# A change to a kernel

A Trainium2 kernel in Tile for eight cores. Each change is traced through the code before it is run; then its result is given, and at the end why.

## The inputs

From the reference program:

~~~python
kernel_name = 'mk_adaln_d1_jaxref_r8_0b6c38'
~~~

The reference program's inputs, by name, type and shape, before any split over the cores:

~~~text
L0_attn_x: bfloat16 [8, 512, 256]
L0_attn_W_Q: bfloat16 [16, 128, 256]
L0_attn_W_K: bfloat16 [16, 128, 256]
L0_attn_W_V: bfloat16 [16, 128, 256]
L0_attn_W_O: bfloat16 [16, 256, 128]
L0_ffn_Wg: bfloat16 [256, 8]
L0_ffn_bg: bfloat16 [8]
L0_ffn_Wgate: bfloat16 [6, 256, 128]
L0_ffn_bgate: bfloat16 [6, 128]
L0_ffn_Wup: bfloat16 [6, 256, 128]
L0_ffn_bup: bfloat16 [6, 128]
L0_ffn_Wdown: bfloat16 [6, 128, 256]
L0_ffn_bdown: bfloat16 [6, 256]
L0_ffn_Ws_up: bfloat16 [256, 256]
L0_ffn_bs_up: bfloat16 [256]
L0_ffn_Ws_down: bfloat16 [256, 256]
L0_ffn_bs_down: bfloat16 [256]
L0_c: bfloat16 [8, 256]
L0_wmod: bfloat16 [256, 1536]
~~~

## The kernel

This version passes the check below.

~~~python
import math
import concourse.bass as bass
import concourse.tile as tile
from concourse import mybir
from concourse.libnrt import ArmIdentity, get_dma_mask_from_physical
F32 = mybir.dt.float32
BF = mybir.dt.bfloat16
ACT = mybir.ActivationFunctionType
ALU = mybir.AluOpType
AX = mybir.AxisListType
POOL = mybir.EngineType.Pool
NH, DH, D, S = 16, 128, 256, 512
NT = 4
TS = ((0, 1, 2), (3,))
NE, H = 6, 128
SCALE = 1.0 / math.sqrt(DH)
EPS = 1e-5
def input_shard_spec():
    b = ("core_a", "core_b", "hbm")
    return {"L0_attn_x": (b, None, None), "L0_c": (b, None)}
def kernel(tc: tile.TileContext, ins: dict, outs: list) -> None:
    nc = tc.nc
    out = outs[0]
    x = ins["L0_attn_x"]
    with (
        tc.sbuf_pool(name="const", bufs=1) as cst,
        tc.sbuf_pool(name="work", bufs=3) as wk,
        tc.psum_pool(name="ps", bufs=8) as ps,
    ):
        xs = cst.tile([128, NT, D], BF, name="xs")
        rows = cst.tile([14, 128], BF, name="rows")
        wmod = cst.tile([128, 2, 6 * D], BF, name="wmod")
        WT = cst.tile([128, 3, 2, NH, 128], BF, name="WT")
        WoT = cst.tile([128, NH, D], BF, name="WoT")
        wg = cst.tile([128, 2, 8], BF, name="wg")
        bg = cst.tile([128, 8], BF, name="bg")
        wga = cst.tile([128, 2, NE, H], BF, name="wga")
        wup = cst.tile([128, 2, NE, H], BF, name="wup")
        wsu = cst.tile([128, 2, 2 * H], BF, name="wsu")
        wdn = cst.tile([128, NE + 2, D], BF, name="wdn")
        bdn = cst.tile([128, D], BF, name="bdn")
        xr = x[0].rearrange("(t p) d -> p t d", p=128)
        cT = cst.tile([128, 2], BF, name="cT")
        nc.sync.dma_start(out=xs[:, 0:2, :], in_=xr[:, 0:2, :])
        nc.scalar.dma_start(out=xs[:, 2:4, :], in_=xr[:, 2:4, :])
        nc.sync.dma_start(out=cT[:], in_=ins["L0_c"][0].rearrange("(k p) -> p k", p=128))
        wmr = ins["L0_wmod"].rearrange("(k p) n -> p k n", p=128)
        def load_t(name, a, b):
            w = ins["L0_attn_" + name][a:b].rearrange("h r c -> (h r) c")
            if name == "W_O":
                dst = WoT[:, a:b, :].rearrange("p h d -> p (h d)")[:, None, :]
            else:
                dst = WT[:, ("W_Q", "W_K", "W_V").index(name), :, a:b, :].rearrange("p k h e -> p k (h e)")
            nc.sync.dma_start_transpose(out=dst, in_=w)
        nc.sync.dma_start(out=wmod[:, :, 0:2 * D], in_=wmr[:, :, 0:2 * D])
        for a, b in ((0, 2), (2, 4)):
            for name in ("W_Q", "W_K", "W_V"):
                load_t(name, a, b)
        nc.sync.dma_start(out=wmod[:, :, 2 * D:], in_=wmr[:, :, 2 * D:])
        for a, b in ((4, 8), (8, 16)):
            for name in ("W_Q", "W_K", "W_V"):
                load_t(name, a, b)
        load_t("W_O", 0, 8)
        def load_ffn(i):
            if i == 0:
                nc.sync.dma_start(out=rows[0:6, :], in_=ins["L0_ffn_bgate"][:, :])
                nc.sync.dma_start(out=rows[6:12, :], in_=ins["L0_ffn_bup"][:, :])
                nc.sync.dma_start(out=rows[12:14, :], in_=ins["L0_ffn_bs_up"][:].rearrange("(a b) -> a b", a=2))
                nc.sync.dma_start(out=bdn[0:6, :], in_=ins["L0_ffn_bdown"][:, :])
                nc.sync.dma_start(out=bdn[6:7, :], in_=ins["L0_ffn_bs_down"][None, :])
            elif i == 1:
                nc.sync.dma_start(out=wdn[:, 0:NE], in_=ins["L0_ffn_Wdown"].rearrange("n p d -> p n d"))
                nc.sync.dma_start(out=wdn[:, NE:], in_=ins["L0_ffn_Ws_down"].rearrange("(n p) d -> p n d", p=128))
            elif i == 2:
                nc.sync.dma_start(out=wg[:], in_=ins["L0_ffn_Wg"].rearrange("(k p) n -> p k n", p=128))
                nc.sync.dma_start(out=bg[0:1, :], in_=ins["L0_ffn_bg"][None, :])
                nc.sync.dma_start(out=wsu[:], in_=ins["L0_ffn_Ws_up"].rearrange("(k p) n -> p k n", p=128))
            else:
                k = i - 3
                for w, name in ((wga, "L0_ffn_Wgate"), (wup, "L0_ffn_Wup")):
                    nc.sync.dma_start(out=w[:, k], in_=ins[name].rearrange("n (k p) h -> k p n h", p=128)[k])
        ident = cst.tile([128, 128], BF, name="ident")
        nc.gpsimd.memset(ident[:], 1.0)
        nc.gpsimd.affine_select(ident[:], ident[:], [[1, 128]], ALU.is_equal, 0.0, base=0, channel_multiplier=-1)
        mhalf = cst.tile([128, NT], F32, name="mhalf")
        nc.gpsimd.memset(mhalf[:], -0.5)
        nc.gpsimd.memset(bdn[:], 0.0)
        nc.gpsimd.memset(bg[:], 0.0)
        ones = cst.tile([128, 128], BF, name="ones")
        nc.vector.memset(ones[:], 1.0)
        shift = cst.tile([128, 1], F32, name="shift")
        nc.vector.memset(shift[:], -18.0)
        V = cst.tile([128, NT, NH, 130], BF, name="V")
        sel = cst.tile([128, NE, 128], BF, name="sel")
        def ln_stats(src, tiles, name, side=lambda i: None):
            n = len(tiles)
            st = wk.tile([128, n, 6], F32, name="st" + name, tag="st")
            mv = wk.tile([128, n, 2], F32, name="mv" + name, tag="mv")
            rs = wk.tile([128, n], F32, name="rs" + name, tag="rs")
            for i, t in enumerate(tiles):
                nc.vector.bn_stats(st[:, i, :], src[:, t, :])
                side(i)
            for i in range(n):
                nc.vector.bn_aggr(mv[:, i, :], st[:, i, :])
            side(n)
            nc.vector.tensor_scalar(rs[:], mv[:, :, 1], EPS, None, ALU.add)
            nc.gpsimd.tensor_tensor(rs[:], rs[:], mhalf[:, 0:n], ALU.pow)
            return mv, rs
        def ln_apply(src, tiles, dst_bf, stats):
            mv, rs = stats
            for i, t in enumerate(tiles):
                nc.vector.tensor_scalar(dst_bf[:, i, :], src[:, t, :], mv[:, i, 0:1], rs[:, i:i + 1],
                                        ALU.subtract, ALU.mult)
        sc_e = cst.tile([128, 2], F32, name="sc_e")
        sc_r = cst.tile([128, 2], F32, name="sc_r")
        sc_f = cst.tile([128, 2], F32, name="sc_f")
        scT = cst.tile([128, 2, 3], BF, name="scT")
        mod = cst.tile([128, 12], F32, name="mod")
        diag = cst.tile([128, 4, 128], BF, name="diag")
        gab = [cst.tile([128, D], BF, name=f"gab{i}") for i in range(2)]
        gb = gab[1]
        rt = cst.tile([128, 14], F32, name="rt")
        def silu_c(i):
            if i == 0:
                nc.vector.tensor_scalar(sc_e[:], sc_e[:], 1.0, None, ALU.add)
            elif i == 1:
                nc.vector.reciprocal(sc_r[:], sc_e[:])
            elif i == 2:
                nc.vector.tensor_tensor(scT[:, :, 0], cT[:], sc_r[:], ALU.mult)
        def mod_h():
            m_ps = ps.tile([128, 4], F32, name="m_psh", tag="b")
            for j in range(4):
                for k in range(2):
                    nc.tensor.matmul(m_ps[:, j:j + 1], wmod[:, k, j * 128:(j + 1) * 128], scT[:, k, 0:1],
                                     start=(k == 0), stop=(k == 1 and j < 2))
                if j >= 2:
                    nc.tensor.matmul(m_ps[:, j:j + 1], ones[0:1, :], ones[0:1, 0:1], start=False, stop=True)
            nc.vector.tensor_copy(mod[:, 0:4], m_ps[:])
        def silu_split():
            nc.vector.tensor_tensor(sc_f[:], cT[:], sc_r[:], ALU.mult)
            for i in range(3):
                if i:
                    nc.vector.tensor_copy(scT[:, :, i], sc_f[:])
                if i < 2:
                    nc.vector.tensor_tensor(sc_f[:], sc_f[:], scT[:, :, i], ALU.subtract)
        def mod_rest():
            m_ps = ps.tile([128, 8, 3], F32, name="m_psr", tag="b")
            for j in range(4, 12):
                for k in range(2):
                    c = (j if j < 6 else j + 4 if j < 8 else j - 2) * 128
                    w = wmod[:, k, c:c + 128]
                    nc.tensor.matmul(m_ps[:, j - 4, :], w, scT[:, k, :], start=(k == 0), stop=(k == 1))
            nc.vector.tensor_reduce(mod[:, 4:12], m_ps[:], AX.X, ALU.add)
            sg = cst.tile([128, 4], F32, name="gsign")
            m = mod[:, 4:8]
            nc.vector.tensor_scalar(sg[:], m, 0.0, 2.0, ALU.is_ge, ALU.mult)
            nc.vector.tensor_scalar(sg[:], sg[:], -1.0, None, ALU.add)
            nc.vector.tensor_tensor(m, m, sg[:], ALU.mult)
            nc.vector.tensor_scalar(m, m, 0.25, None, ALU.max)
            nc.vector.tensor_tensor(m, m, sg[:], ALU.mult)
            for k in range(4):
                nc.vector.tensor_scalar(diag[:, k, :], ident[:], mod[:, 4 + k:5 + k], None, ALU.mult)
            nc.vector.tensor_scalar(mod[:, 10:12], mod[:, 10:12], 1.0, None, ALU.add)
        def gate_row(i):
            g_ps = ps.tile([128, D], F32, name=f"g_ps{i}", tag="b")
            nc.tensor.matmul(g_ps[:], ones[:], diag[:, 2 * i:2 * i + 2, :].rearrange("p a b -> p (a b)"),
                             start=True, stop=True)
            nc.vector.tensor_copy(gab[i][:], g_ps[:])
        def bias_cols():
            rt_ps = ps.tile([128, 14], BF, name="rt_ps", tag="b")
            nc.tensor.transpose(rt_ps[:], rows[:], ident[0:14, 0:14])
            nc.vector.tensor_copy(rt[:], rt_ps[:])
        hn = cst.tile([128, NT, D], BF, name="hn")
        hT = cst.tile([128, 2, S], BF, name="hT")
        wdg = wdn
        bdg = bdn
        tp1 = {}
        def LN1_t(hf):
            for k in range(2):
                tp = tp1[(hf, k)] = ps.tile([128, 256], BF, name=f"tp{k}{hf}", tag="b")
                for i in range(2):
                    nc.tensor.transpose(tp[:, i * 128:(i + 1) * 128], hn[:, hf * 2 + i, k * 128:(k + 1) * 128],
                                        ident[:])
        def LN1_e(hf):
            c = slice(hf * 256, hf * 256 + 256)
            nc.scalar.activation(hT[:, 0, c], tp1[(hf, 0)][:], ACT.Identity, bias=mod[:, 0:1], scale=mod[:, 2:3])
            nc.vector.tensor_scalar(hT[:, 1, c], tp1[(hf, 1)][:], mod[:, 3:4], mod[:, 1:2], ALU.mult, ALU.add)
        QT = cst.tile([128, NH, S], BF, name="QT")
        KT = cst.tile([128, NH, S], BF, name="KT")
        zT = cst.tile([128, NH, S], BF, name="zT")
        def weights_o(h):
            nc.gpsimd.tensor_tensor(WoT[:, h:h + 2, :], WoT[:, h:h + 2, :],
                                    gab[0][:, None, :].broadcast_to([128, 2, D]), ALU.mult)
        pps = {}
        def proj_pe(h, cs):
            for m in range(2):
                if (h, m) not in pps:
                    pps[(h, m)] = ps.tile([128, S], F32, name=f"qk{h}_{m}", tag="b")
                for k in range(2):
                    nc.tensor.matmul(pps[(h, m)][:, cs], WT[:, m, k, h, :], hT[:, k, cs], start=(k == 0), stop=(k == 1))
        def proj_act(h):
            for m, dst in ((0, QT), (1, KT)):
                nc.scalar.activation(dst[:, h, :], pps.pop((h, m))[:], ACT.Copy)
        def proj(h):
            proj_pe(h, slice(0, S))
            proj_act(h)
        def projv(h):
            for t2 in range(2):
                projv_t(h, t2)
        def projv_t(h, t2):
            p_ps = ps.tile([128, 2, 2, 128], F32, name=f"v{h}_{t2}", tag="b")
            for i in range(2):
                t = t2 * 2 + i
                for k in range(2):
                    nc.tensor.matmul(p_ps[:, i], hT[:, k, t * 128:(t + 1) * 128], WT[:, 2, k, h:h + 2, :],
                                     start=(k == 0), stop=(k == 1))
            nc.vector.tensor_copy(V[:, t2 * 2:t2 * 2 + 2, h:h + 2, 0:128], p_ps[:])
        rls = cst.tile([128, NH, NT], F32, name="rls")
        pts = {}
        zs = {}
        def scores(h, half):
            q0, q1 = TS[half][0] * 128, TS[half][-1] * 128 + 128
            for bi, kts in enumerate(((0,), (1, 2)) if half == 0 else ((0, 1, 2, 3),)):
                n = sum(q1 - max(q0, kt * 128) for kt in kts)
                s_ps = ps.tile([128, n], F32, name=f"s{h}_{half}_{bi}", tag="b")
                P = wk.tile([128, n], BF, name=f"p{h}_{half}_{bi}", tag=f"P{n}_{bi}", bufs=4)
                off, dg = 0, []
                for kt in kts:
                    lo = max(q0, kt * 128)
                    w = q1 - lo
                    nc.tensor.matmul(s_ps[:, off:off + w], KT[:, h, kt * 128:(kt + 1) * 128], QT[:, h, lo:lo + w],
                                     start=True, stop=True)
                    for t in range(lo // 128, q1 // 128):
                        pts[(h, kt, t)] = P[:, off + t * 128 - lo:off + t * 128 - lo + 128]
                    if lo == kt * 128:
                        dg.append(off // 128)
                    off += w
                nc.scalar.activation(P[:], s_ps[:], ACT.Exp, bias=shift[:], scale=SCALE)
                d = P[:].rearrange("p (a b) -> p a b", b=128)[:, dg[0]:dg[-1] + 1:max(1, dg[-1] - dg[0]), :]
                nc.gpsimd.affine_select(d, d, [[0, len(dg)], [1, 128]], ALU.is_ge, 0.0, base=0, channel_multiplier=-1)
        def group(h, half):
            if half == 0:
                return [(h, t) for t in TS[0]], rls[:, h, 0:3], zT[:, h, 0:384]
            return [(h, 3), (h + 1, 3)], rls[:, h:h + 2, 3], zT[:, h:h + 2, 384:512]
        pvs = {}
        def pv(h, half):
            pv_pe(h, half)
            pv_dve(h, half)
        def pv_pe(h, half=1):
            items = group(h, half)[0]
            z_ps = pvs[(h, half)] = ps.tile([128, len(items), 130], F32, name=f"z{h}_{half}", tag="b")
            for i, (g, t) in enumerate(items):
                for kt in range(t + 1):
                    nc.tensor.matmul(z_ps[:, i, 0:129], pts.pop((g, kt, t)), V[:, kt, g, 0:129], start=(kt == 0),
                                     stop=(kt == t))
        def pv_dve(h, half=1):
            items, rl, _ = group(h, half)
            n, z_ps = len(items), pvs.pop((h, half))
            nc.vector.reciprocal(rl, z_ps[:, :, 128])
            z = wk.tile([128, n, 128], BF, name=f"zz{h}_{half}", tag=f"zz{half}", bufs=6)
            nc.vector.tensor_tensor(z[:], z_ps[:, :, 0:128], rl[:, :, None].broadcast_to([128, n, 128]), ALU.mult)
            if half == 0:
                nc.sync.dma_start_transpose(out=zT[:, h, 0:384].rearrange("p (a b) -> p a b", b=128),
                                            in_=z[:].rearrange("p a b -> p (a b)"))
            else:
                zs[(h, half)] = z
        def ztrans(h):
            items, _, dst = group(h, 1)
            t_ps = ps.tile([128, 2, 128], BF, name=f"zt{h}", tag="b")
            z = zs.pop((h, 1))
            for i in range(2):
                nc.tensor.transpose(t_ps[:, i, :], z[:, i, :], ident[:])
            if h < 12:
                nc.vector.tensor_copy(dst, t_ps[:])
            else:
                nc.scalar.activation(dst, t_ps[:], ACT.Copy)
        acc = {}
        def wout(h, half):
            if h == 0:
                for t in TS[half][0::2]:
                    n = min(2, TS[half][-1] + 1 - t)
                    a = ps.tile([128, n, D], F32, name=f"o{t}", tag="b")
                    for i in range(n):
                        acc[t + i] = a[:, i, :], i == 0
            for t in TS[half]:
                a, first = acc[t]
                nc.tensor.matmul(a, zT[:, h, t * 128:(t + 1) * 128], WoT[:, h, :],
                                 start=(h == 0 and first), stop=(h == NH - 1), skip_group_check=True)
            if h == NH - 1:
                for t in TS[half]:
                    nc.vector.tensor_tensor(x2[:, t, :], acc[t][0], xs[:, t, :], ALU.add)
        x2 = cst.tile([128, NT, D], F32, name="x2")
        TN = [len(t) for t in TS]
        ws = [cst.tile([128, TN[i], 8], BF, name=f"w{i}") for i in range(2)]
        for i in range(2):
            nc.vector.memset(ws[i][:], 1.0)
        h2T_ = [cst.tile([128, 2, TN[i] * 128], BF, name=f"h2T{i}") for i in range(2)]
        hid_ = [cst.tile([128, NE + 2, TN[i] * 128], BF, name=f"hid{i}") for i in range(2)]
        wT_ = [cst.tile([128, TN[i] * 128], BF, name=f"wT{i}") for i in range(2)]
        st2 = {}
        rtr = {}
        def ln2_stats(half, side=lambda i: None):
            st2[half] = ln_stats(x2, TS[half], f"2{half}", side)
        def ln2_norm(half):
            hn2 = wk.tile([128, TN[half], D], BF, name=f"hn2_{half}", tag=f"hn2{half}", bufs=1)
            ln_apply(x2, TS[half], hn2, st2[half])
            st2[half] = hn2
        def ln2_a(half):
            ln2_stats(half)
            ln2_norm(half)
        def ln2_b(half):
            hn2, h2T = st2[half], h2T_[half]
            tps = []
            for k in range(2):
                tp = ps.tile([128, TN[half] * 128], BF, name=f"tp2{half}_{k}", tag="b")
                tps.append(tp)
                for i in range(TN[half]):
                    nc.tensor.transpose(tp[:, i * 128:(i + 1) * 128], hn2[:, i, k * 128:(k + 1) * 128], ident[:])
            nc.scalar.activation(h2T[:, 0, :], tps[0][:], ACT.Identity, bias=mod[:, 8:9], scale=mod[:, 10:11])
            nc.vector.tensor_scalar(h2T[:, 1, :], tps[1][:], mod[:, 11:12], mod[:, 9:10], ALU.mult, ALU.add)
        def router_a(half):
            h2T, n = h2T_[half], TN[half]
            gt_ps = ps.tile([128, n, 8], F32, name=f"gt{half}", tag="b")
            for i in range(n):
                for k in range(2):
                    nc.tensor.matmul(gt_ps[:, i, :], h2T[:, k, i * 128:(i + 1) * 128], wg[:, k, :],
                                     start=(k == 0), stop=False)
                nc.tensor.matmul(gt_ps[:, i, :], ones[:], bg[:], start=False, stop=True)
            gl = wk.tile([128, n, 8], F32, name=f"gl{half}", tag=f"gl{half}", bufs=1)
            srt = wk.tile([128, n, 8], F32, name=f"srt{half}", tag=f"srt{half}", bufs=1)
            msk = wk.tile([128, n, 8], F32, name=f"msk{half}", tag=f"msk{half}", bufs=1)
            sm = wk.tile([128, n], F32, name=f"sm{half}", tag=f"sm{half}", bufs=1)
            for i in range(n):
                nc.vector.max(srt[:, i, :], gt_ps[:, i, :])
            nc.vector.tensor_tensor(gl[:], gt_ps[:], srt[:, :, 0:1].broadcast_to([128, n, 8]), ALU.subtract)
            nc.scalar.activation(gl[:], gl[:], ACT.Tanh, scale=0.5)
            nc.vector.tensor_tensor(msk[:], gt_ps[:], srt[:, :, 5:6].broadcast_to([128, n, 8]), ALU.is_ge)
            rtr[half] = gl, msk, sm
        def router_c(half):
            gl, msk, sm = rtr[half]
            nc.vector.scalar_tensor_tensor(msk[:], gl[:], 1.0, msk[:], ALU.add, ALU.mult)
            nc.vector.tensor_scalar(gl[:], gl[:], -1.0, 1.0, ALU.mult, ALU.add)
            nc.vector.reciprocal(gl[:], gl[:])
        def router_d(half):
            for i in range(3):
                router_e(half, i)
        def router_e(half, i):
            gl, msk, sm = rtr[half]
            if i == 0:
                nc.vector.tensor_tensor(gl[:], msk[:], gl[:], ALU.mult)
            if i == 1:
                nc.vector.tensor_reduce(sm[:], gl[:], AX.X, ALU.add)
            if i < 2:
                return
            nc.vector.reciprocal(sm[:], sm[:])
            nc.vector.tensor_tensor(ws[half][:, :, 0:6], gl[:, :, 0:6],
                                    sm[:, :, None].broadcast_to([128, TN[half], 6]), ALU.mult)
        def router_b(half):
            w_ps = ps.tile([8, TN[half] * 128], BF, name=f"wps{half}", tag="b")
            for i in range(TN[half]):
                nc.tensor.transpose(w_ps[:, i * 128:(i + 1) * 128], ws[half][:, i, :], ident[:])
            nc.scalar.activation(wT_[half][0:8, :], w_ps[:], ACT.Copy)
        y = hn
        gus = {}
        def gu_pe(half, n):
            h2T, N = h2T_[half], TN[half] * 128
            if (half, n) not in gus:
                if half == 0:
                    gus[(half, n)] = [ps.tile([128, N], F32, name=f"gu{half}_{n}_{j}", tag="b")[:] for j in range(2)]
                else:
                    t = ps.tile([128, 2, N], F32, name=f"gu{half}_{n}", tag="b")
                    gus[(half, n)] = [t[:, 0], t[:, 1]]
            for j in range(2):
                for k in range(2):
                    w = (wga, wup)[j][:, k, n, :] if n < NE else wsu[:, k, j * 128:(j + 1) * 128]
                    nc.tensor.matmul(gus[(half, n)][j], w, h2T[:, k, :], start=(k == 0), stop=(k == 1))
        def gu_act(half, n):
            hid, gu = hid_[half], gus[(half, n)]
            if n < NE:
                sg = wk.tile([128, TN[half] * 128], BF, name=f"sg{half}_{n}", tag=f"sg{half}", bufs=2)
                nc.scalar.activation(sg[:], gu[0], ACT.Silu, bias=rt[:, n:n + 1])
                gus[(half, n)] = gu, sg
            else:
                for j in range(2):
                    nc.scalar.activation(hid[:, NE + j, :], gu[j], ACT.Silu, bias=rt[:, 12 + j:13 + j])
        def gu_mm(half, n):
            gu_pe(half, n)
            gu_act(half, n)
        def gu_dve(half, n):
            if n < NE:
                gu, sg = gus.pop((half, n))
                nc.vector.scalar_tensor_tensor(hid_[half][:, n, :], gu[1], rt[:, 6 + n:7 + n], sg[:], ALU.add, ALU.mult)
        def ffn_gu(half, n):
            gu_mm(half, n)
            gu_dve(half, n)
        def ffn_w(half, n):
            m, N = (1, 3)[half], TN[half] * 128
            wb = ps.tile([128, m, N], F32, name=f"wb{half}_{n}", tag="b")
            for j in range(m):
                nc.tensor.matmul(wb[:, j], sel[:, n + j, :], wT_[half][:], start=True, stop=True)
            h = hid_[half][:, n:n + m, :]
            if half == 0 and n in (2, 3):
                nc.vector.tensor_tensor(h, h, wb[:], ALU.mult)
                return
            wbs = wk.tile([128, m, N], BF, name=f"wbs{half}_{n}", tag="wbs", bufs=3)
            nc.scalar.activation(wbs[:], wb[:], ACT.Copy)
            nc.vector.tensor_tensor(h, h, wbs[:], ALU.mult)
        def ffn_down(half, i):
            hid, wT, t = hid_[half], wT_[half], TS[half][i]
            y_ps = ps.tile([128, D], F32, name=f"y{half}_{i}", tag="b")
            order = [NE, NE + 1] + list(range(NE))
            for n in order:
                nc.tensor.matmul(y_ps[:], hid[:, n, i * 128:(i + 1) * 128], wdg[:, n, :], start=(n == NE), stop=False)
            nc.tensor.matmul(y_ps[:], wT[:, i * 128:(i + 1) * 128], bdg[:], start=False, stop=True)
            nc.vector.tensor_tensor(y[:, t, :], y_ps[:], x2[:, t, :], ALU.add)
        def last_tile(p, what):
            if "s" in what:
                scores(2 * p, 1)
                scores(2 * p + 1, 1)
            if "v" in what:
                pv(2 * p - 2, 1)
            if "z" in what and p >= 2:
                ztrans(2 * p - 4)
            for g in (2 * p - 10, 2 * p - 9) if "o" in what else ():
                wout(g, 1)
        def row_check():
            ok = wk.tile([128, 2, NH * NT], BF, name="ok", tag="ok", bufs=1)
            r = rls[:].rearrange("p a b -> p (a b)")
            nc.gpsimd.tensor_scalar(ok[:, 0], r, 1e-22, None, ALU.is_ge)
            nc.gpsimd.tensor_scalar(ok[:, 1], r, 1e22, None, ALU.is_le)
            return ok
        def row_total(ok):
            c_ps = ps.tile([1, 2 * NH * NT], F32, name="c_ps", tag="b")
            nc.tensor.matmul(c_ps[:], ones[:, 0:1], ok[:].rearrange("p a b -> p (a b)"), start=True, stop=True)
            flag = cst.tile([1, 1], mybir.dt.int32, name="flag")
            with nc.allow_low_precision("an exact integer count"):
                nc.vector.tensor_reduce(flag[:], c_ps[:], AX.X, ALU.add)
            return flag
        def safe_attention():
            nc.vector.tensor_copy(x2[:], xs[:])
            fs, fz, fo = (ps.tile([128, n], F32, name="f" + c, tag="b") for c, n in zip("szo", (S, 128, D)))
            ft = ps.tile([128, S], BF, name="ft", tag="b")
            with tc.For_i(0, NH) as h:
                hs = bass.ds(h, 1)
                for t in range(NT):
                    n = (t + 1) * 128
                    s_ps, t_ps, z_ps, o_ps = fs[:, 0:n], ft[:, 0:n], fz, fo
                    nc.tensor.matmul(s_ps, QT[:, hs, t * 128:n], KT[:, hs, 0:n], start=True, stop=True)
                    sm = wk.tile([128, S], F32, name=f"fsm{t}", tag="fsm", bufs=2)
                    nc.scalar.activation(sm[:, 0:n], s_ps, ACT.Copy, scale=SCALE)
                    nc.gpsimd.affine_select(sm[:, n - 128:n], sm[:, n - 128:n], [[-1, 128]], ALU.is_ge, -1e9, base=0,
                                            channel_multiplier=1)
                    mx = wk.tile([128, 2], F32, name=f"fmx{t}", tag="fmx", bufs=1)
                    nc.vector.tensor_reduce(mx[:, 0:1], sm[:, 0:n], AX.X, ALU.max)
                    nc.vector.tensor_scalar(sm[:, 0:n], sm[:, 0:n], mx[:, 0:1], None, ALU.subtract)
                    nc.scalar.activation(sm[:, 0:n], sm[:, 0:n], ACT.Exp, accum_out=mx[:, 1:2])
                    nc.vector.reciprocal(mx[:, 1:2], mx[:, 1:2])
                    P = wk.tile([128, S], BF, name=f"fp{t}", tag="P512_0", bufs=4)
                    nc.vector.tensor_scalar(P[:, 0:n], sm[:, 0:n], mx[:, 1:2], None, ALU.mult)
                    for kt in range(t + 1):
                        nc.tensor.transpose(t_ps[:, kt * 128:(kt + 1) * 128], P[:, kt * 128:(kt + 1) * 128], ident[:])
                    PT = wk.tile([128, S], BF, name=f"fpt{t}", tag="P512_0", bufs=4)
                    nc.vector.tensor_copy(PT[:, 0:n], t_ps)
                    for kt in range(t + 1):
                        nc.tensor.matmul(z_ps[:], V[:, kt, hs, 0:128], PT[:, kt * 128:(kt + 1) * 128],
                                         start=(kt == 0), stop=(kt == t))
                    nc.vector.tensor_copy(zT[:, hs, t * 128:n], z_ps[:])
                    nc.tensor.matmul(o_ps[:], zT[:, hs, t * 128:n], WoT[:, hs, :], start=True, stop=True)
                    nc.vector.tensor_tensor(x2[:, t, :], x2[:, t, :], o_ps[:], ALU.add)
        def redo():
            safe_attention()
            for half in range(2):
                ln2_a(half)
                ln2_b(half)
                if half == 0:
                    router_a(0)
                    router_c(0)
                    router_d(0)
                    router_b(0)
                    for n in range(4):
                        gus.pop((0, n), None)
                        ffn_gu(0, n)
                    gu_pe(0, 4)
        def prep_ffn(n):
            if n < NE + 2:
                nc.gpsimd.tensor_tensor(wdg[:, n], wdn[:, n], gb[:], ALU.mult)
            else:
                nc.gpsimd.tensor_tensor(bdg[:], bdn[:], gb[:], ALU.mult)
        gath = cst.tile([128, 7, NT, D], BF, name="gath")
        def warm(name, n, cols=256):
            d_ps = ps.tile([128, cols], F32, name="warm" + name, tag="b")
            for i in range(n):
                nc.tensor.matmul(d_ps[:].rearrange("p (a b) -> p a b", b=128), ones[:],
                                 ones[:, None, :].broadcast_to([128, cols // 128, 128]), start=True, stop=True)
        def at(f, h, *a):
            if 0 <= h < NH:
                f(h, *a)
        nc.gpsimd.memset(V[:, :, 0:2, 128:130], 1.0)
        ALL = {mybir.EngineType.PE, POOL, mybir.EngineType.SP, mybir.EngineType.DVE, mybir.EngineType.Activation}
        with tc.manual_schedule(engines=ALL):
            nc.scalar.activation(sc_e[:], cT[:], ACT.Exp, scale=-1.0)
            sta = ln_stats(xs, (0, 1), "1a", lambda i: silu_c(i - 2))
            silu_c(1)
            stb = ln_stats(xs, (2, 3), "1b", lambda i: silu_c(i + 2))
            warm("a", 18)
            mod_h()
            ln_apply(xs, (0, 1), hn, sta)
            warm("b", 3)
            LN1_t(0)
            ln_apply(xs, (2,), hn[:, 2:3, :], (stb[0][:, 0:1], stb[1][:, 0:1]))
            LN1_e(0)
            ln_apply(xs, (3,), hn[:, 3:4, :], (stb[0][:, 1:2], stb[1][:, 1:2]))
            warm("c", 3)
            proj_pe(0, slice(0, 256))
            LN1_t(1)
            LN1_e(1)
            projv_t(0, 0)
            nc.gpsimd.memset(V[:, :, 2:NH, 128:130], 1.0)
            silu_split()
        with tc.manual_schedule(engines={mybir.EngineType.PE, POOL, mybir.EngineType.SP}):
            proj_pe(0, slice(256, S))
            proj_act(0)
            projv_t(0, 1)
            proj(1)
            wos = {5: 0, 7: 2, 8: 4, 9: 6, 10: 8, 11: 10, 12: 12, 13: 14}
            wouts = {h: (h - 6,) for h in range(6, 10)} | {10: (4, 5), 11: (6, 7), 12: (8, 9)}
            wouts |= {h: (h - 3,) for h in range(13, 16)} | {17: (13,), 18: (14,), 19: (15,)}
            for h in range(NH + 4):
                at(scores, h, 0)
                if h % 2 == 1:
                    at(projv, h + 1)
                if h < NH - 1:
                    at(pv, h - 1, 0)
                at(proj, h + 2)
                for g in wouts.get(h, ()) if h != NH - 1 else ():
                    wout(g, 0)
                if h in wos:
                    weights_o(wos[h])
                if h == 1:
                    mod_rest()
                if h == 3:
                    gate_row(0)
                if h == 4:
                    load_t("W_O", 8, 16)
                if 5 <= h < 10:
                    load_ffn(h - 5)
                if h == 1:
                    nc.gpsimd.memset(sel[:], 1.0)
                if h == 3 or h == 4:
                    for w in wT_[h - 3:h - 2]:
                        nc.gpsimd.memset(w[:], 0.0)
                if h == 2:
                    nc.gpsimd.affine_select(sel[:], sel[:], [[1, NE], [0, 128]], ALU.is_equal, 0.0, base=0,
                                            channel_multiplier=-1)
                if h == 8:
                    gate_row(1)
                    bias_cols()
                if h >= NH - 1:
                    last_tile(h - NH + 1, "s")
                if h == NH - 1:
                    pv(h - 1, 0)
                    for g in wouts[h]:
                        wout(g, 0)
                if h == NH:
                    pv(NH - 1, 0)
                if h >= NH:
                    last_tile(h - NH + 1, "v" if h == NH else "vz")
                if 9 <= h < 15:
                    prep_ffn(h - 9)
                elif h >= 17:
                    prep_ffn(h - 11)
        with tc.manual_schedule(engines={mybir.EngineType.PE, POOL, mybir.EngineType.DVE, mybir.EngineType.Activation}):
            last_tile(5, "svzo")
            last_tile(6, "s")
            ln2_stats(0)
            last_tile(6, "vzo")
            last_tile(7, "s")
            nc.scalar.activation(sc_e[:], pts[(NH - 1, 3, 3)][:, 0:2], ACT.Silu)
            ln2_norm(0)
            last_tile(7, "vzo")
            pv_pe(14)
            wout(6, 1)
            wout(7, 1)
            ln2_b(0)
            pv_dve(14)
            for g in range(8, 12):
                wout(g, 1)
            last_tile(8, "z")
            router_a(0)
            gu_mm(0, 0)
            last_tile(9, "z")
            wout(12, 1)
            wout(13, 1)
            gu_mm(0, 1)
            ok = row_check()
            router_c(0)
            wout(14, 1)
            wout(15, 1)
            router_e(0, 0)
            ln2_stats(1, lambda i: router_e(0, i + 1))
            nc.gpsimd.memset(gath[:, :, 0, 0], 0.0)
            gu_dve(0, 0)
            gu_mm(0, 2)
            flag = row_total(ok)
            gu_mm(0, 3)
            ln2_norm(1)
            gu_dve(0, 1)
            router_b(0)
            gu_dve(0, 2)
            ln2_b(1)
            gu_dve(0, 3)
            gu_pe(0, 4)
        total = nc.values_load(flag[0:1, 0:1], min_val=0, max_val=256 * NH * NT,
                               skip_runtime_bounds_check_because="two tests of 128 * NH * NT rows")
        with tc.If(total != 256 * NH * NT, preferred_fallthrough_block=False):
            redo()
        with tc.manual_schedule(engines={mybir.EngineType.PE, POOL, mybir.EngineType.DVE, mybir.EngineType.Activation}):
            gu_mm(1, 0)
            router_a(1)
            gu_dve(1, 0)
            gu_act(0, 4)
            ffn_w(0, 0)
            router_c(1)
            gu_dve(0, 4)
            router_d(1)
            gu_mm(0, 5)
            ffn_w(0, 1)
            gu_dve(0, 5)
            gu_mm(0, 6)
            ffn_w(0, 2)
            ffn_w(0, 3)
            ffn_gu(1, 1)
            router_b(1)
            ffn_w(0, 4)
            ffn_gu(1, 2)
            ffn_w(0, 5)
            ffn_gu(1, 3)
            ffn_gu(1, 4)
            ffn_down(0, 0)
            ffn_gu(1, 5)
            ffn_w(1, 0)
            ffn_gu(1, 6)
            ffn_down(0, 1)
            ffn_w(1, 3)
            ffn_down(0, 2)
            ffn_down(1, 0)
        arms = [ArmIdentity(k, n=128) for k in range(128)]
        by_logical = {a.logical: a.pa for a in arms}
        pieces = [(0, 1), (1, 2), (2, 3), (3, 4)]
        with tc.collective(replica_groups=[list(range(8))], shared_outs=[gath[:]], sems=len(pieces)) as cc:
            for arm in tc.SwitchCoreId([POOL, mybir.EngineType.SP], n=128):
                r = arm.logical % 8
                base = arm.logical - r
                dst = by_logical[base]
                for (t0, t1), recv in zip(pieces, cc.sems):
                    if r == 0:
                        inc = sum(bin(get_dma_mask_from_physical(by_logical[base + k].phys, dst.phys)).count("1")
                                  for k in range(1, 8))
                        cc.wait_entry_barrier(synchronizes=[gath[:, :, t0:t1, :]])
                        cc.wait_inc(recv, inc, acquire=[gath[:, :, t0:t1, :]])
                        nc.sync.dma_start(out=out[0, t0 * 128:t1 * 128].rearrange("(t p) d -> p t d", p=128),
                                          in_=y[:, t0:t1, :])
                        for t in range(t0, t1):
                            nc.sync.dma_start(out=out[1:8, t * 128:(t + 1) * 128].rearrange("r p d -> p r d"),
                                              in_=gath[:, :, t, :])
                    else:
                        cc.remote_dma(gath[:, r - 1, t0:t1, :], y[:, t0:t1, :], remote_sem=recv, pid=dst.pnc,
                                      routing_id=dst.rid,
                                      dma_engine_mask=get_dma_mask_from_physical(arm.pa.phys, dst.phys))
~~~

## The check

Each version is built for the chip and then run in the instruction-level simulator with its race detector on. The run must end, and the outputs must be finite and agree with the reference within bounds. A version can fail by a data race, a semaphore race, a deadlock, NaN or inf, wrong values, a read of memory that it has not written, or a refusal by the build. The simulator fills memory that was never written with NaN and refuses most reads of bytes that still belong to an earlier tile. Tile gives a tile its slot at its first write; tiles of one tag take their slots in the order in which the code first writes them, while other ready work may be reordered; a deadlock over slots is found when the kernel is built.

## Change 1, to the kernel above

~~~diff
--- before.py
+++ after.py
@@ -366,23 +366,24 @@
             h2T, N = h2T_[half], TN[half] * 128
             if (half, n) not in gus:
                 if half == 0:
-                    gus[(half, n)] = [ps.tile([128, N], F32, name=f"gu{half}_{n}_{j}", tag="b")[:] for j in range(2)]
+                    gu = [ps.tile([128, N], F32, name=f"gu{half}_{n}_{j}", tag="b")[:] for j in range(2)]
                 else:
                     t = ps.tile([128, 2, N], F32, name=f"gu{half}_{n}", tag="b")
-                    gus[(half, n)] = [t[:, 0], t[:, 1]]
+                    gu = [t[:, 0], t[:, 1]]
+                gus[(half, n)] = [gu, None]
             for j in range(2):
                 for k in range(2):
                     w = (wga, wup)[j][:, k, n, :] if n < NE else wsu[:, k, j * 128:(j + 1) * 128]
-                    nc.tensor.matmul(gus[(half, n)][j], w, h2T[:, k, :], start=(k == 0), stop=(k == 1))
+                    nc.tensor.matmul(gus[(half, n)][0][j], w, h2T[:, k, :], start=(k == 0), stop=(k == 1))
         def gu_act(half, n):
-            hid, gu = hid_[half], gus[(half, n)]
+            hid, e = hid_[half], gus[(half, n)]
             if n < NE:
-                sg = wk.tile([128, TN[half] * 128], BF, name=f"sg{half}_{n}", tag=f"sg{half}", bufs=2)
-                nc.scalar.activation(sg[:], gu[0], ACT.Silu, bias=rt[:, n:n + 1])
-                gus[(half, n)] = gu, sg
+                if e[1] is None:
+                    e[1] = wk.tile([128, TN[half] * 128], BF, name=f"sg{half}_{n}", tag=f"sg{half}", bufs=4)
+                nc.scalar.activation(e[1][:], e[0][0], ACT.Silu, bias=rt[:, n:n + 1])
             else:
                 for j in range(2):
-                    nc.scalar.activation(hid[:, NE + j, :], gu[j], ACT.Silu, bias=rt[:, 12 + j:13 + j])
+                    nc.scalar.activation(hid[:, NE + j, :], e[0][j], ACT.Silu, bias=rt[:, 12 + j:13 + j])
         def gu_mm(half, n):
             gu_pe(half, n)
             gu_act(half, n)
@@ -404,7 +405,8 @@
                 return
             wbs = wk.tile([128, m, N], BF, name=f"wbs{half}_{n}", tag="wbs", bufs=3)
             nc.scalar.activation(wbs[:], wb[:], ACT.Copy)
-            nc.vector.tensor_tensor(h, h, wbs[:], ALU.mult)
+            eng = nc.gpsimd if half == 0 and n in (0, 1, 4) else nc.vector
+            eng.tensor_tensor(h, h, wbs[:], ALU.mult)
         def ffn_down(half, i):
             hid, wT, t = hid_[half], wT_[half], TS[half][i]
             y_ps = ps.tile([128, D], F32, name=f"y{half}_{i}", tag="b")
@@ -438,13 +440,13 @@
             return flag
         def safe_attention():
             nc.vector.tensor_copy(x2[:], xs[:])
-            fs, fz, fo = (ps.tile([128, n], F32, name="f" + c, tag="b") for c, n in zip("szo", (S, 128, D)))
+            fs = ps.tile([128, S], F32, name="fs", tag="b")
             ft = ps.tile([128, S], BF, name="ft", tag="b")
             with tc.For_i(0, NH) as h:
                 hs = bass.ds(h, 1)
                 for t in range(NT):
                     n = (t + 1) * 128
-                    s_ps, t_ps, z_ps, o_ps = fs[:, 0:n], ft[:, 0:n], fz, fo
+                    s_ps, t_ps, z_ps, o_ps = fs[:, 0:n], ft[:, 0:n], fs[:, 0:128], fs[:, 128:128 + D]
                     nc.tensor.matmul(s_ps, QT[:, hs, t * 128:n], KT[:, hs, 0:n], start=True, stop=True)
                     sm = wk.tile([128, S], F32, name=f"fsm{t}", tag="fsm", bufs=2)
                     nc.scalar.activation(sm[:, 0:n], s_ps, ACT.Copy, scale=SCALE)
@@ -462,11 +464,11 @@
                     PT = wk.tile([128, S], BF, name=f"fpt{t}", tag="P512_0", bufs=4)
                     nc.vector.tensor_copy(PT[:, 0:n], t_ps)
                     for kt in range(t + 1):
-                        nc.tensor.matmul(z_ps[:], V[:, kt, hs, 0:128], PT[:, kt * 128:(kt + 1) * 128],
+                        nc.tensor.matmul(z_ps, V[:, kt, hs, 0:128], PT[:, kt * 128:(kt + 1) * 128],
                                          start=(kt == 0), stop=(kt == t))
-                    nc.vector.tensor_copy(zT[:, hs, t * 128:n], z_ps[:])
-                    nc.tensor.matmul(o_ps[:], zT[:, hs, t * 128:n], WoT[:, hs, :], start=True, stop=True)
-                    nc.vector.tensor_tensor(x2[:, t, :], x2[:, t, :], o_ps[:], ALU.add)
+                    nc.vector.tensor_copy(zT[:, hs, t * 128:n], z_ps)
+                    nc.tensor.matmul(o_ps, zT[:, hs, t * 128:n], WoT[:, hs, :], start=True, stop=True)
+                    nc.vector.tensor_tensor(x2[:, t, :], x2[:, t, :], o_ps, ALU.add)
         def redo():
             safe_attention()
             for half in range(2):
@@ -477,10 +479,12 @@
                     router_c(0)
                     router_d(0)
                     router_b(0)
-                    for n in range(4):
-                        gus.pop((0, n), None)
-                        ffn_gu(0, n)
-                    gu_pe(0, 4)
+                    for n in range(5):
+                        gu_pe(0, n)
+                        if n < 4:
+                            gu_act(0, n)
+                        if n < 2:
+                            gu_dve(0, n)
         def prep_ffn(n):
             if n < NE + 2:
                 nc.gpsimd.tensor_tensor(wdg[:, n], wdn[:, n], gb[:], ALU.mult)
@@ -606,9 +610,7 @@
             ln2_norm(1)
             gu_dve(0, 1)
             router_b(0)
-            gu_dve(0, 2)
             ln2_b(1)
-            gu_dve(0, 3)
             gu_pe(0, 4)
         total = nc.values_load(flag[0:1, 0:1], min_val=0, max_val=256 * NH * NT,
                                skip_runtime_bounds_check_because="two tests of 128 * NH * NT rows")
@@ -617,23 +619,25 @@
         with tc.manual_schedule(engines={mybir.EngineType.PE, POOL, mybir.EngineType.DVE, mybir.EngineType.Activation}):
             gu_mm(1, 0)
             router_a(1)
-            gu_dve(1, 0)
             gu_act(0, 4)
+            gu_dve(0, 2)
             ffn_w(0, 0)
             router_c(1)
-            gu_dve(0, 4)
+            gu_dve(0, 3)
             router_d(1)
             gu_mm(0, 5)
             ffn_w(0, 1)
+            gu_dve(0, 4)
+            gu_mm(0, 6)
+            router_b(1)
+            ffn_w(0, 2)
             gu_dve(0, 5)
-            gu_mm(0, 6)
-            ffn_w(0, 2)
             ffn_w(0, 3)
+            gu_dve(1, 0)
+            ffn_w(0, 4)
             ffn_gu(1, 1)
-            router_b(1)
-            ffn_w(0, 4)
+            ffn_w(0, 5)
             ffn_gu(1, 2)
-            ffn_w(0, 5)
             ffn_gu(1, 3)
             ffn_gu(1, 4)
             ffn_down(0, 0)
~~~

### Trace

1. The hunks, in order.
 - `gu_pe`: an entry of `gus` becomes the list `[gu, None]`; matmuls go through `[0][j]`. Tag "b" in PSUM.
 - `gu_act`: `sg` is allocated only if `e[1] is None`; tag `sg{half}` goes from 2 to 4 slots.
 - `ffn_w`: the product for half 0, n in (0, 1, 4), moves to GpSimd.
 - `safe_attention`: `fz` and `fo` go; `z_ps` is `fs[:, 0:128]` and `o_ps` is `fs[:, 128:384]`.
 - `redo`: `gu_pe` for n = 0..4, `gu_act` for n < 4, `gu_dve` for n < 2.
 - Second block: `gu_dve(0, 2)` and `gu_dve(0, 3)` leave it for the last block.
 - Last block: `gu_dve(0, 2..5)`, `gu_dve(1, 0)`, `router_b(1)` and the `ffn_w` calls are reordered.

2. Does every `gus` access find its entry? Before the branch, `gu_mm(0, 0..3)` and `gu_pe(0, 4)` make five entries, and `gu_dve(0, 0)` and `gu_dve(0, 1)` pop two. Keys 2, 3 and 4 remain.
 In `redo`, n = 0 and 1 are absent, so fresh tiles are made, and `gu_dve` pops them again. For n = 2 and 3, `gu_pe` rewrites the old tiles and `gu_act` rewrites the old `e[1]`. For n = 4 only the matmuls run.
 After the branch the keys are again 2, 3, 4, with `e[1]` set for 2 and 3 and None for 4. `gu_act(0, 4)` fills the last before `gu_dve(0, 4)`. The unpack `gu, sg = gus.pop((half, n))` takes a two-element list. For n = 6 the else arm uses `e[0][j]`. Both the taken and untaken path therefore leave the operands of `gu_dve(0, 2)` in the same tiles, since 2 and 3 are not reallocated in the branch.

3. PSUM slots before the branch; 8 slots of tag "b". At `gu_mm(0, 3)`, `gu0_1`, `gu0_2` and `gu0_3` take at most 6, and `c_ps` one; the `o3` bank is released by the add of `wout(15, 1)`, which precedes on DVE. `gu_dve(0, 1)` releases `gu0_1`, leaving 4. `router_b(0)` takes 1 (5), `ln2_b(1)` 2 (7), `gu_pe(0, 4)` 2 (9 only if nothing is released). The `w_ps` is read by an ACT copy and the two `tp2` tiles by ACT and DVE, none waiting for `gu_pe(0, 4)`. The PE waits for one of them and continues.

4. Slots inside the branch. Since `redo` writes `gu0_2_0` and `gu0_3_0` again, those first halves stay live too: 6 held, 2 free. Do 2 suffice?
 `safe_attention` now has exactly two tiles, `fs` and `ft`, last used by the loop. Then `tp20_0` and `tp20_1` take both; ACT and DVE release them. `gt0` takes one, released by max, subtract and is_ge; `wps0` one, released by the ACT copy. `gu0_0_0` and `gu0_0_1` take two; silu releases the first, `gu_dve(0, 0)` the second, and `gu_dve(0, 0)` needs only `sg` and `rt`. `gu0_1` likewise. The n = 2, 3, 4 matmuls take no new slot. `ln2_b(1)` takes two. The largest simultaneous need is 2. The old four tiles of `safe_attention` would not fit here; the merging of `fz` and `fo` into `fs` is what makes room.

5. Does the merged bank hold up? One trip, t = 3: `s_ps` covers `fs[:, 0:512]`, 2048 bytes, one bank. The ACT copy to `sm` reads it; `P`, `PT` descend from `sm`, so the z matmuls come after that read by data dependence, and Tile tracks the overlap in the same tile. z accumulates kt = 0..3 in columns 0..127 and ends. The copy to `zT` reads it. The o matmul reads that `zT`, then writes columns 128..383 with `start=True`. The Trainium skill's PSUM page says that clears only written-bits of the bank, and z is finished and already read. The add to `x2` reads o before the next `s_ps`, by the same-tile dependence. For t = 0, `s_ps` is 128 columns; o at 128..383 is written before it is read. The operands `z_ps` and `o_ps` are already access patterns, so dropping `[:]` is consistent.

6. `sg0` slots: 4. Live at the branch are `sg0_2` and `sg0_3`; the branch needs at most two more, for `sg0_0` and `sg0_1`, whose earlier holders ended at `gu_dve(0, 0)` and `gu_dve(0, 1)`. With the former 2 slots this would have stuck. `sg0_4` is first written before `gu_dve(0, 2)` in code order. If it had to wait for that slot, would a cycle arise? DVE reaches `gu_dve(0, 2)` after the `router_a(1)` DVE operations, which need only PE results; none needs `gu_act(0, 4)`. No cycle. Growth is 2·768 + 2·256 = 2048 bytes per partition; the tiles total roughly 185 KiB, well below about 208 KiB.

7. Slots after the branch. Held 6, `gu1_0` makes 7, `gt1` 8. `wb0_0` needs a release: `gt1` goes by DVE operations that precede everything else there, or `gu0_2_1` by `gu_dve(0, 2)`. The silu results it needs were made earlier. Next, `gu0_5_0` and `gu0_5_1`: `gu0_3_1` is released by `gu_dve(0, 3)`, whose DVE predecessors, `router_c(1)` included, need only the Tanh that precedes `gu_act(0, 4)` on ACT. At `gu_mm(0, 6)` the long holders are `gu1_0`, `gu0_5_1` and at most `gu0_4_1`; room is ample. `w_ps` of `router_b(1)` and `wb0_2`, `wb0_3` follow.
 Is there a circle at `router_b(1)`? PE waits for `ws[1]` from `router_d(1)` on DVE, which lies ahead of `ffn_w(0, 2)`'s product that waits for `wb0_2` behind it on PE. One direction only. `gu1_0` held until `gu_dve(1, 0)` costs one slot throughout.

8. Are producers before consumers for each `ffn_w`? `hid` n = 0, 1 come from the second block (and from `redo`); n = 2 from `gu_dve(0, 2)`, before `ffn_w(0, 2)`; n = 3 likewise; `gu_dve(0, 4)` before `ffn_w(0, 4)`; `gu_dve(0, 5)` before `ffn_w(0, 5)`. `gu_dve(1, 0)` comes before `ffn_w(1, 0)`. `router_b(1)` still precedes `ffn_w(1, 0)`, the first reader of `wT_[1]`.

9. GpSimd products: `h` is `hid_[0][:, n:n+1, :]`, `wbs` is `[128, 1, 384]` BF in SBUF; no PSUM operand, because `wb` is first copied by ACT. The n = 2, 3 arm, which does read PSUM, returns earlier on VectorE. POOL is in the block's engine set, and `ffn_down(0, i)` reads `hid` through tracked tile accesses. The `wbs` slots, 3, are released by GpSimd or DVE in order. `prep_ffn` already multiplies BF tiles there. The product is the same elementwise multiply, into BF.

10. Weighing: no fault was met. The riskiest access is the reuse of the held PSUM tiles across the branch with 2 free slots; it is closed by `fs` serving as s, z and o and by the `gu_dve` calls for `n < 2` in `redo`. What remains is slot handling by the builder around the branch. The forecast is that the version should pass.

Verdict before the run: it passes the check (chance of passing: 83 in 100).

### Result

The version passed the check.

## Why change 1 passed

A near version deadlocked:

~~~text
concourse.bass_interp.DeadlockException: Deadlock detected!
Tile fs_1382 (needed by I-1386, BassTileLoopBlock from kernel.py::445) is waiting for a slot of tag 'b' of pool 'ps' (bufs=8); only 6 of that tag's slots are held (by gu0_2_0_1332, gu0_2_1_1333, gu0_3_0_1344, gu0_3_1_1345, gu0_4_0_1366, gu0_4_1_1367), but this control-flow block can't start until as many are free as its body uses.
If the tiles on a line above must be live at the same time, raise bufs= for their tag or give some of them another tag.
Core 0, ins I-1493, InstBNStats from kernel.py::101 deadlocked waiting for instruction I-1417, InstTensorTensor from kernel.py::471 to complete in instruction I-1493
[cut]
~~~

From that version to this one:

~~~diff
--- before.py
+++ after.py
@@ -441,5 +441,5 @@
         def safe_attention():
             nc.vector.tensor_copy(x2[:], xs[:])
-            fs, fz, fo = (ps.tile([128, n], F32, name="f" + c, tag="b") for c, n in zip("szo", (S, 128, D)))
+            fs = ps.tile([128, S], F32, name="fs", tag="b")
             ft = ps.tile([128, S], BF, name="ft", tag="b")
             with tc.For_i(0, NH) as h:
@@ -447,5 +447,5 @@
                 for t in range(NT):
                     n = (t + 1) * 128
-                    s_ps, t_ps, z_ps, o_ps = fs[:, 0:n], ft[:, 0:n], fz, fo
+                    s_ps, t_ps, z_ps, o_ps = fs[:, 0:n], ft[:, 0:n], fs[:, 0:128], fs[:, 128:128 + D]
                     nc.tensor.matmul(s_ps, QT[:, hs, t * 128:n], KT[:, hs, 0:n], start=True, stop=True)
                     sm = wk.tile([128, S], F32, name=f"fsm{t}", tag="fsm", bufs=2)
@@ -465,9 +465,9 @@
                     nc.vector.tensor_copy(PT[:, 0:n], t_ps)
                     for kt in range(t + 1):
-                        nc.tensor.matmul(z_ps[:], V[:, kt, hs, 0:128], PT[:, kt * 128:(kt + 1) * 128],
+                        nc.tensor.matmul(z_ps, V[:, kt, hs, 0:128], PT[:, kt * 128:(kt + 1) * 128],
                                          start=(kt == 0), stop=(kt == t))
-                    nc.vector.tensor_copy(zT[:, hs, t * 128:n], z_ps[:])
-                    nc.tensor.matmul(o_ps[:], zT[:, hs, t * 128:n], WoT[:, hs, :], start=True, stop=True)
-                    nc.vector.tensor_tensor(x2[:, t, :], x2[:, t, :], o_ps[:], ALU.add)
+                    nc.vector.tensor_copy(zT[:, hs, t * 128:n], z_ps)
+                    nc.tensor.matmul(o_ps, zT[:, hs, t * 128:n], WoT[:, hs, :], start=True, stop=True)
+                    nc.vector.tensor_tensor(x2[:, t, :], x2[:, t, :], o_ps, ALU.add)
         def redo():
             safe_attention()
~~~

The place most likely to break was the PSUM pool around the branch. `redo()` reuses the n = 2, 3 and 4 entries of `gus`, so both halves of each stay held: 6 of the 8 slots of tag "b".

The near version's message lists those six tiles and states the deciding rule: a control-flow block "can't start until as many are free as its body uses". Its loop body used `fs`, `fz`, `fo` and `ft`, four tiles with two slots free. `fs` waited at the loop block. The `InstBNStats` wait on core 0 is likely the LN2 statistics of `redo()` behind the unfinished loop.

Here the body uses only `fs` and `ft`, two tiles for two slots. The closing line is `fs[:, 0:n], ft[:, 0:n], fs[:, 0:128], fs[:, 128:128 + D]`.

Sharing one bank is sound by data dependence. The z matmuls need `PT`, which descends from the read of `s_ps`. The o matmul needs `zT`, which is copied from z. So z is finished and read before the o matmul's `start=True`, which by the Trainium skill's PSUM page clears written-bits over the bank and leaves data alone. Within a trip the next `s_ps` write overlaps `o_ps`, so Tile orders it after the add. The first `s_ps` of the next trip covers only columns 0 to 127, clear of `o_ps`; there the full barrier at the back edge of `tc.For_i(0, NH)` stands between the two.

On a chip. No chip run of this version is shown, and a pass in the simulator leaves that open.

The trace in hindsight. The forecast was right. Step 4 decided it: 6 held, 2 free, four old tiles too many; the message confirms that count and names the same six tiles. Step 5 closed the merged bank.

Step 7 is false in "Held 6, gu1_0 makes 7, gt1 8". After the branch nothing reads `gu0_2_0` or `gu0_3_0`, so 4 are held, `gu1_0` makes 5 and `gt1` 6; `wb0_0`, the seventh, needs no release. The error was on the cautious side.

Step 4 is false in "needs only `sg` and `rt`": `gu_dve` also reads `gu[1]`. The count of 2 stands.

Step 5's "by the same-tile dependence" gives too weak a reason for the trip it follows, t = 3: the next `s_ps` is then in the next trip and does not overlap `o_ps`, and the barrier at the loop's back edge orders it. The order itself holds.

Steps 1 and 8 are false in "second block": `gu_dve(0, 0)` and `gu_dve(0, 1)` stand in the third `manual_schedule` block of the kernel, the one that `gu_dve(0, 2)` and `gu_dve(0, 3)` leave. Nothing rests on the number.

Step 6's "With the former 2 slots this would have stuck" is not run. The pass settles the doubt about slots around the branch.

To carry over. When Tile PSUM tiles are kept live across a branch that contains a loop whose body uses none of them, as here, count the held slots, including tiles that the branch rewrites, and check that the rest cover every tile the loop body uses. If one tile then serves several results, check that each earlier result is read before the next overwrites it.
